# A change to a kernel

A Trainium2 kernel in Tile for eight cores. Each change is traced through the code before it is run; then its result is given, and at the end why.

## The inputs

From the reference program:

~~~python
kernel_name = 'mk_macaron_d1_jaxref_r8_b718cc'
~~~

The reference program's inputs, by name, type and shape, before any split over the cores:

~~~text
L0_attn_x: bfloat16 [8, 256, 128]
L0_attn_W_q: bfloat16 [128, 128]
L0_attn_W_k: bfloat16 [128, 128]
L0_attn_W_v: bfloat16 [128, 128]
L0_attn_W_o: bfloat16 [128, 128]
L0_ffn_gate_w: bfloat16 [8, 128]
L0_ffn_shared_gate: bfloat16 [256, 128]
L0_ffn_shared_up: bfloat16 [256, 128]
L0_ffn_shared_down: bfloat16 [128, 256]
L0_ffn_r_gate: bfloat16 [8, 256, 128]
L0_ffn_r_up: bfloat16 [8, 256, 128]
L0_ffn_r_down: bfloat16 [8, 128, 256]
~~~

## The kernel

This version passes the check below. Lines that stand in the diff are not repeated here, as marked.

~~~python
import math
import numpy as np
from concourse import mybir
A = mybir.AluOpType
F = mybir.ActivationFunctionType
X = mybir.AxisListType.X
BF = mybir.dt.bfloat16
F16 = mybir.dt.float16
F32 = mybir.dt.float32
U32 = mybir.dt.uint32
# ... lines 11 to 18 stand in the diff
    import ml_dtypes
    d = np.arange(H) % 8
    freq = np.exp(-math.log(10000.0) * (2.0 * (d // 2)) / 8.0)
    col = np.arange(256)
    pos = 2 * (col % 128) + col // 128
    ang = freq[:, None] * pos[None, :]
    c = np.cos(ang)
# ... lines 26 to 37 stand in the diff
    pass
def kernel(tc, ins, outs):
    nc = tc.nc
    V, S, P, T = nc.vector, nc.scalar, nc.gpsimd, nc.tensor
    out = outs[0]
    bf_np, f32_np = _tables()
    id_d = nc.inline_tensor(bf_np[0], name="mk_const_id")
    cb_d = nc.inline_tensor(bf_np[1], name="mk_const_cs")
    cf_d = nc.inline_tensor(f32_np, name="mk_const_f32")
    with tc.sbuf_pool(name="w", bufs=1) as wp:
        k = Ctx()
# ... lines 49 to 55 stand in the diff
        sgn = wt("sgn", [128, 2, 128])
        sun = wt("sun", [128, 2, 128])
        sdn = wt("sdn", [128, 256])
        wn = wt("wn", [128, 4, 128])
        sgT = wt("sgT", [128, 1, 256])
        suT = wt("suT", [128, 1, 256])
        sdT = wt("sdT", [128, 2, 128])
        rgT = wt("rgT", [128, 1, 2048])
        ruT = wt("ruT", [128, 1, 2048])
        rdT = wt("rdT", [128, 2, 1024])
        wT = wt("wT", [128, 4, 128])
        xin = ins["L0_attn_x"][:, :, :].rearrange("b t h -> (b t) h")
        nc.sync.dma_start(out=k.x[:], in_=xin.rearrange("(p j) h -> p j h", j=2))
        def tr(t, ap):
            nc.sync.dma_start_transpose(out=t[:], in_=ap)
        tr(ruT, ins["L0_ffn_r_up"][:, :, :].rearrange("e f h -> (e f) h"))
        tr(rgT, ins["L0_ffn_r_gate"][:, :, :].rearrange("e f h -> (e f) h"))
# ... lines 73 to 338 stand in the diff
            )
            cc.wait_inc(recv, 16, acquire=[every[:]])
        nc.sync.dma_start(out=out[:, :, :].rearrange("r (p j) h -> p r (j h)", j=2), in_=every[:])
~~~

## The check

Each version is built for the chip and then run in the instruction-level simulator with its race detector on. The run must end, and the outputs must be finite and agree with the reference within bounds. A version can fail by a data race, a semaphore race, a deadlock, NaN or inf, wrong values, a read of memory that it has not written, or a refusal by the build. The simulator fills memory that was never written with NaN and refuses most reads of bytes that still belong to an earlier tile. Tile gives a tile its slot at its first write; tiles of one tag take their slots in the order in which the code first writes them, while other ready work may be reordered; a deadlock over slots is found when the kernel is built.

## Change 1, to the kernel above

~~~diff
--- before.py
+++ after.py
@@ -11,8 +11,9 @@
 H = 128
 NE = 8
 EPS = 1e-5
-SHIFT = 8.0
-QCLAMP = 100.0
+SAFE = (70.0 * 8.0**0.5) ** 2
+GROUPS = [list(range(8))]
+ET = mybir.EngineType
 def input_shard_spec():
     return {"L0_attn_x": (("core_a", "core_b", "hbm"), None, None)}
 def _tables():
@@ -26,12 +27,16 @@
     s = np.sin(ang) * np.where(d % 2 == 0, -1.0, 1.0)[:, None]
     sc = 8.0**-0.25
     cs = np.stack([c * sc, c * sc, s * sc, s * sc], axis=1).reshape(H, 4 * 256)
+    i = np.arange(H)
     ident = np.eye(H)
-    bf = (ident.astype(ml_dtypes.bfloat16), cs.astype(ml_dtypes.bfloat16))
+    swap = np.eye(H)[i ^ 1]
+    block = (i[:, None] // 8 == i[None, :] // 8).astype(np.float64)
+    idt = np.concatenate([ident, swap, block], axis=1)
+    bf = (idt.astype(ml_dtypes.bfloat16), cs.astype(ml_dtypes.bfloat16))
     jm = np.zeros((H, 4))
     for j in range(4):
         jm[:, j] = (np.arange(H) % 32) // 8 == j
-    f32 = np.concatenate([np.arange(H)[:, None], np.full((H, 1), -SHIFT), jm, np.zeros((H, 2))], axis=1)
+    f32 = np.concatenate([np.arange(H)[:, None], np.zeros((H, 1)), jm, np.zeros((H, 2))], axis=1)
     f32[:, 6:8] = -0.5
     return bf, f32.astype(np.float32)
 class Ctx:
@@ -49,7 +54,7 @@
         def wt(name, shape, dt=BF):
             return wp.tile(shape, dt, name=name)
         k.x = wt("x", [128, 2, H])
-        idt = wt("idt", [128, 128])
+        idt = wt("idt", [128, 384])
         cb = wt("cb", [128, 1024])
         cf = wt("cf", [128, 8], F32)
         gw = wt("gw", [8, H])
@@ -73,266 +78,417 @@
         tr(rdT, ins["L0_ffn_r_down"][:, :, :].rearrange("e h f -> (e h) f"))
         nc.scalar.dma_start(out=idt[:], in_=id_d[:, :])
         nc.scalar.dma_start(out=gw[:], in_=ins["L0_ffn_gate_w"][:, :])
+        P.dma_start(out=cf[:], in_=cf_d[:, :])
         nc.scalar.dma_start(out=sgn[:], in_=ins["L0_ffn_shared_gate"][:, :].rearrange("(f p) h -> p f h", p=128))
         nc.scalar.dma_start(out=sun[:], in_=ins["L0_ffn_shared_up"][:, :].rearrange("(f p) h -> p f h", p=128))
-        P.dma_start(out=cf[:], in_=cf_d[:, :])
-        P.dma_start(out=sdn[:], in_=ins["L0_ffn_shared_down"][:, :])
+        nc.scalar.dma_start(out=sdn[:], in_=ins["L0_ffn_shared_down"][:, :])
         for i, w in enumerate("qkvo"):
-            P.dma_start(out=wn[:, i], in_=ins["L0_attn_W_" + w][:, :])
-        P.dma_start(out=cb[:], in_=cb_d[:, :])
-        ident = idt[:]
+            nc.sync.dma_start(out=wn[:, i], in_=ins["L0_attn_W_" + w][:, :])
+        nc.sync.dma_start(out=cb[:], in_=cb_d[:, :])
+        ident = idt[:, 0:128]
+        swap = idt[:, 128:256]
+        block = idt[:, 256:384]
         ctab = cb[:, 0:512].rearrange("p (a t) -> p a t", a=2)
         stab = cb[:, 512:1024].rearrange("p (a t) -> p a t", a=2)
         iotap = cf[:, 0:1]
         jmask = cf[:, 2:6]
-        shift = cf[:, 1:2]
         mhalf = cf[:, 6:8]
-        wqT, wkT, wvT, woT = (wT[:, i : i + 1] for i in range(4))
-        iota = wt("iota", [128, 1024], F16)
-        P.iota(iota[:], pattern=[[1, 1024]], base=0, channel_multiplier=0, allow_small_or_imprecise_dtypes=True)
+        wqT, wkT, wvT, woT = (wT[:, i] for i in range(4))
+        junk = wt("junk", [128, 512])
+        V.memset(junk[:], 0.0)
         ones = wt("ones", [128, 128])
         V.memset(ones[:], 1.0)
         vaug = wt("vaug", [128, 2, 16, 9])
         V.memset(vaug[:], 1.0)
+        iota = wt("iota", [128, 1024], F16)
+        P.iota(iota[:], pattern=[[1, 1024]], base=0, channel_multiplier=0, allow_small_or_imprecise_dtypes=True)
         gwT = wt("gwT", [128, 8])
         nsg = wt("nsg", [128, 8], F32)
+        gwc = wt("gwc", [8, 128], F32)
+        gws = wt("gws", [8, 1], F32)
+        gwn = wt("gwn", [8, 2, 128])
+        gwT2 = wt("gwT2", [128, 2, 8])
+        wog = wt("wog", [128, 2, 8])
         wsw = wt("wsw", [128, 2, 128])
-        def prep_weights(pp):
-            p1 = pp.tile([128, 4, 128], BF, name="pw1", tag="xe", bufs=2)
-            for f in range(2):
-                T.transpose(p1[:, f], sgn[:, f], ident)
-                T.transpose(p1[:, 2 + f], sun[:, f], ident)
-            S.copy(sgT[:, 0], p1[:, 0:2].rearrange("p a b -> p (a b)"))
-            S.copy(suT[:, 0], p1[:, 2:4].rearrange("p a b -> p (a b)"))
-            p2 = pp.tile([128, 6, 128], BF, name="pw2", tag="xe", bufs=2)
+        m8b = wt("m8b", [128, 2, 8], F32)
+        ixb_ = wt("ixb_", [128, 2, 8], U32)
+        def warm(dst, n):
+            for _ in range(n):
+                T.matmul(dst, lhsT=ident, rhs=junk[:], start=True, stop=True, skip_group_check=True)
+        def stats(sp, xt, n):
+            st = sp.tile([128, 2, 6], F32, name=f"st{n}")
+            mv = sp.tile([128, 2, 2], F32, name=f"mv{n}")
+            rs = sp.tile([128, 2], F32, name=f"rs{n}")
+            nmr = sp.tile([128, 2], F32, name=f"nmr{n}")
+            ve = sp.tile([128, 2], F32, name=f"ve{n}")
+            for j in range(2):
+                V.bn_stats(st[:, j], xt[:, j])
+            for j in range(2):
+                V.bn_aggr(mv[:, j], st[:, j])
+            V.tensor_scalar(ve[:], mv[:, :, 1], EPS, None, A.add)
+            P.tensor_tensor(rs[:], ve[:], mhalf, A.pow)
+            return mv, rs, nmr
+        def normed(sp, xt, mv, rs, nmr, n):
+            y = sp.tile([128, 2, H], BF, name=f"y{n}")
+            V.scalar_tensor_tensor(nmr[:], mv[:, :, 0], -1.0, rs[:], A.mult, A.mult)
+            for j in range(2):
+                S.activation(y[:, j], xt[:, j], F.Identity, bias=nmr[:, j : j + 1], scale=rs[:, j : j + 1])
+            return y
+        def pick(lg, m8, ix):
+            for j in range(2):
+                V.max(m8[:, j], lg[:, j])
+            for j in range(2):
+                V.max_index(ix[:, j], m8[:, j], lg[:, j])
+        def ffn(xt, n, out_dt):
+            first = n == 1
+            with tc.sbuf_pool(name=f"f{n}", bufs=1) as sp, tc.psum_pool(name=f"fp{n}", bufs=1, reuse_waits="tile") as pp:
+                def ps(name, tag, shape, dt=F32):
+                    bufs = {"misc": 1, "xe": 2, "gu": 4, "acc": 1}[tag]
+                    return pp.tile(shape, dt, name=f"{name}{n}", tag=tag, bufs=bufs)
+                def sb(name, shape, dt=BF):
+                    return sp.tile(shape, dt, name=f"{name}{n}")
+                acc = ps("acc", "acc", [128, 2, 256])
+                accf = acc[:].rearrange("p j t -> p (j t)")
+                if first:
+                    m8, ix = sb("m8", [128, 2, 8], F32), sb("ix", [128, 2, 8], U32)
+                    warm(accf, 5)
+                    px = ps("px", "xe", [128, 2, 128], BF)
+                    xT = sb("xT", [128, 2, 128])
+                    for j in range(2):
+                        T.transpose(px[:, j], xt[:, j], ident)
+                    S.copy(xT[:], px[:])
+                    pg = ps("pg", "misc", [128, 8], BF)
+                    T.transpose(pg[:], gw[:], ident[0:8, 0:8])
+                else:
+                    m8, ix = m8b, ixb_
+                mv, rs, nmr = stats(sp, xt, n)
+                if first:
+                    V.tensor_copy(gwT[:], pg[:])
+                    lg = ps("lg", "gu", [128, 3, 8])
+                    for j in range(2):
+                        T.matmul(lg[:, j], lhsT=xT[:, j], rhs=gwT[:], start=True, stop=True)
+                    T.matmul(lg[:, 2], lhsT=ones[:], rhs=gwT[:], start=True, stop=True)
+                    L = sb("L", [128, 2, 8], F32)
+                    V.tensor_scalar(nsg[:], lg[:, 2], -1.0, None, A.mult)
+                    for j in range(2):
+                        V.scalar_tensor_tensor(L[:, j], nsg[:], mv[:, j, 0:1], lg[:, j], A.mult, A.add)
+                    pick(L, m8, ix)
+                key = sb("key", [128, 2], F32)
+                idf = sb("idf", [128, 2], F32)
+                z = sb("z", [128, 2], F32)
+                th = sb("th", [128, 2], F32)
+                rss = sb("rss", [128, 2], F32)
+                D = sb("D", [128, 2, 1024])
+                V.tensor_scalar(key[:], ix[:, :, 0], 128.0, iotap, A.mult, A.add)
+                def onehot(q, j):
+                    c = slice(q * 512, q * 512 + 512)
+                    V.tensor_scalar(D[:, j, c], iota[:, c], key[:, j : j + 1], None, A.is_equal)
+                onehot(0, 0)
+                onehot(0, 1)
+                V.tensor_tensor(z[:], m8[:, :, 0], rs[:], A.mult)
+                S.activation(th[:], z[:], F.Tanh, scale=0.5)
+                y = normed(sp, xt, mv, rs, nmr, n)
+                onehot(1, 0)
+                onehot(1, 1)
+                V.scalar_tensor_tensor(rss[:], th[:], 1.0, rs[:], A.add, A.mult)
+                ys = sb("ys", [128, 2, H])
+                for j in range(2):
+                    V.tensor_scalar(ys[:, j], xt[:, j], mv[:, j, 0:1], rss[:, j : j + 1], A.subtract, A.mult)
+                if first:
+                    p1 = ps("p1", "gu", [128, 4, 128], BF)
+                    for f in range(2):
+                        T.transpose(p1[:, f], sgn[:, f], ident)
+                        T.transpose(p1[:, 2 + f], sun[:, f], ident)
+                    S.copy(sgT[:, 0], p1[:, 0:2].rearrange("p a b -> p (a b)"))
+                    S.copy(suT[:, 0], p1[:, 2:4].rearrange("p a b -> p (a b)"))
+                warm(accf, 4)
+                pT = ps("pT", "misc", [128, 2, 128], BF)
+                yT = sb("yT", [128, 2, 128])
+                for j in range(2):
+                    T.transpose(pT[:, j], y[:, j], ident)
+                S.copy(yT[:], pT[:])
+                yTf = yT[:].rearrange("p j t -> p (j t)")
+                xe = sb("xe", [128, NE, 2, 128])
+                def gather(q):
+                    for j in range(2):
+                        pe = ps("pe", "xe", [128, 4, 128])
+                        T.matmul(pe[:], lhsT=ys[:, j], rhs=D[:, j, q * 512 : q * 512 + 512], start=True, stop=True)
+                        dst = xe[:, q * 4 : q * 4 + 4, j]
+                        if j == 0:
+                            S.activation(dst, pe[:], F.Copy, scale=0.5)
+                        else:
+                            V.tensor_scalar(dst, pe[:], 0.5, None, A.mult)
+                gather(0)
+                gather(1)
+                V.tensor_copy(idf[:], ix[:, :, 0])
+                dg = sb("dg", [128, 2, 128])
+                for j in range(2):
+                    V.tensor_scalar(dg[:, j], ident, idf[:, j : j + 1], None, A.mult)
+                gs = ps("gs", "gu", [128, 2, 256])
+                us = ps("us", "gu", [128, 2, 256])
+                for f in range(2):
+                    T.matmul(gs[:, f], lhsT=sgT[:, 0, f * 128 : f * 128 + 128], rhs=yTf, start=True, stop=True)
+                for f in range(2):
+                    T.matmul(us[:, f], lhsT=suT[:, 0, f * 128 : f * 128 + 128], rhs=yTf, start=True, stop=True)
+                ss = sb("ss", [128, 2, 256])
+                us_ = sb("us_", [128, 2, 256])
+                hs = sb("hs", [128, 2, 256])
+                S.activation(ss[:], gs[:], F.Silu)
+                S.copy(us_[:], us[:])
+                P.tensor_tensor(hs[:], ss[:], us_[:], A.mult)
+                def expand(w, f):
+                    t = ps("r", "gu", [128, 256])
+                    for e in range(NE):
+                        c = e * 256 + f * 128
+                        T.matmul(
+                            t[:], lhsT=w[:, 0, c : c + 128], rhs=xe[:, e].rearrange("p j t -> p (j t)"),
+                            start=(e == 0), stop=(e == NE - 1),
+                        )
+                    return t
+                ixs = sb("ixs", [128, 256])
+                M = sb("M", [128, NE, 256])
+                h = sb("h", [128, 2, 256])
+                sg = sb("sg", [128, 2, 256])
+                hm = sb("hm", [128, NE, 2, 256])
+                def down(w, lh, last=False):
+                    for j in range(2):
+                        T.matmul(
+                            acc[:, j, 0:128], lhsT=lh[:, j * 128 : j * 128 + 128], rhs=w,
+                            start=down.first, stop=last, skip_group_check=True,
+                        )
+                        down.first = False
+                down.first = True
+                order = [0, 1, 6, 2, 3, 4, 7, 5]
+                pool_e = (6, 7)
+                for f in range(2):
+                    g = expand(rgT, f)
+                    S.activation(sg[:, f], g[:], F.Silu)
+                    if f == 0:
+                        ixb = ps("ixb", "misc", [128, 2, 128])
+                        for j in range(2):
+                            T.matmul(ixb[:, j], lhsT=ones[:], rhs=dg[:, j], start=True, stop=True)
+                        V.tensor_copy(ixs[:], ixb[:].rearrange("p j t -> p (j t)"))
+                        for e in range(NE):
+                            V.tensor_scalar(M[:, e], ixs[:], float(e), None, A.is_equal)
+                    u = expand(ruT, f)
+                    if f == 1:
+                        if first:
+                            prep_late(ps)
+                        for fs in range(2):
+                            down(sdT[:, fs], hs[:, fs])
+                        for e in range(NE):
+                            down(rdT[:, 0, e * 128 : e * 128 + 128], hm[:, e, 0])
+                    V.tensor_tensor(h[:, f], sg[:, f], u[:], A.mult)
+                    for e in order:
+                        eng = P if e in pool_e else V
+                        eng.tensor_tensor(hm[:, e, f], h[:, f], M[:, e], A.mult)
+                for e in order:
+                    down(rdT[:, 1, e * 128 : e * 128 + 128], hm[:, e, 1], e == order[-1])
+                if first:
+                    finish_late()
+                xo = wt(f"xo{n}", [128, 2, H], out_dt)
+                for j in range(2):
+                    V.scalar_tensor_tensor(xo[:, j], acc[:, j, 0:128], 0.5, xt[:, j], A.mult, A.add)
+            return xo
+        late = {}
+        def prep_sd(ps):
+            pass
+        def prep_late(ps):
+            p2 = ps("p2", "xe", [128, 6, 128], BF)
+            p3 = ps("p3", "xe", [128, 2, 128])
             for f in range(2):
                 T.transpose(p2[:, f], sdn[:, f * 128 : f * 128 + 128], ident)
             for i in range(4):
                 T.transpose(p2[:, 2 + i], wn[:, i], ident)
+            for i in range(2):
+                T.matmul(p3[:, i], lhsT=wn[:, i], rhs=swap, start=True, stop=True)
             S.copy(sdT[:], p2[:, 0:2])
-            S.copy(wT[:], p2[:, 2:6])
-        def prep_swap():
+            late.update(p2=p2, p3=p3)
+        def finish_late():
+            S.copy(wT[:], late["p2"][:, 2:6])
+            S.copy(wsw[:], late["p3"][:])
+        def gate_late(pp):
+            V.tensor_reduce(gws[:], gw[:], X, A.add)
+            V.tensor_scalar(gws[:], gws[:], 1.0 / H, None, A.mult)
+            V.tensor_scalar(gwc[:], gw[:], gws[:], None, A.subtract)
+            V.tensor_copy(gwn[:, 0], gwc[:])
+            V.tensor_tensor(gwn[:, 1], gwc[:], gwn[:, 0], A.subtract)
+            pg = pp.tile([128, 2, 8], BF, name="pg2", tag="m", bufs=2)
             for i in range(2):
-                src = wT[:, i].rearrange("p (m two) -> p m two", two=2)
-                dst = wsw[:, i].rearrange("p (m two) -> p m two", two=2)
-                for b in range(2):
-                    P.tensor_copy(dst[:, :, b], src[:, :, 1 - b])
-        def layernorm(sp, xt, n):
-            st = sp.tile([128, 2, 6], F32, name=f"st{n}")
-            mv = sp.tile([128, 2, 2], F32, name=f"mv{n}")
-            ve = sp.tile([128, 2], F32, name=f"ve{n}")
-            rs = sp.tile([128, 2], F32, name=f"rs{n}")
-            y = sp.tile([128, 2, H], BF, name=f"y{n}")
-            for j in range(2):
-                V.bn_stats(st[:, j], xt[:, j])
-            for j in range(2):
-                V.bn_aggr(mv[:, j], st[:, j])
-            P.tensor_scalar(ve[:], mv[:, :, 1], EPS, None, A.add)
-            P.tensor_tensor(rs[:], ve[:], mhalf, A.pow)
-            for j in range(2):
-                V.tensor_scalar(y[:, j], xt[:, j], mv[:, j, 0:1], rs[:, j : j + 1], A.subtract, A.mult)
-            return mv, rs, y
-        def transpose2(sp, pp, y, n, tag, bufs=1):
-            ps = pp.tile([128, 2, 128], BF, name=f"psT{n}", tag=tag, bufs=bufs)
-            yT = sp.tile([128, 2, 128], BF, name=f"yT{n}")
-            for j in range(2):
-                T.transpose(ps[:, j], y[:, j], ident)
-            V.tensor_copy(yT[:], ps[:])
-            return yT
-        def ffn(xt, n, out_dt):
-            xT_raw = None
-            with tc.sbuf_pool(name=f"f{n}", bufs=1) as sp, tc.psum_pool(name=f"fp{n}", bufs=1, reuse_waits="tile") as pp:
-                def ps(name, tag, bufs, shape, dt=F32):
-                    return pp.tile(shape, dt, name=name, tag=tag, bufs=bufs)
-                if n == 1:
-                    pg = ps("pg", "misc", 2, [128, 8], BF)
-                    T.transpose(pg[:], gw[:], ident[0:8, 0:8])
-                    V.tensor_copy(gwT[:], pg[:])
-                    ps8 = ps("ps8", "misc", 2, [128, 8])
-                    T.matmul(ps8[:], lhsT=ones[:], rhs=gwT[:], start=True, stop=True)
-                    V.tensor_scalar(nsg[:], ps8[:], -1.0, None, A.mult)
-                    px = ps("px", "misc", 2, [128, 2, 128], BF)
-                    xT_raw = sp.tile([128, 2, 128], BF, name="xT")
-                    for j in range(2):
-                        T.transpose(px[:, j], xt[:, j], ident)
-                    S.copy(xT_raw[:], px[:])
-                mv, rs, y = layernorm(sp, xt, n)
-                yT = transpose2(sp, pp, y, n, "misc", 2)
-                if n == 1:
-                    prep_weights(pp)
-                lg = ps(f"lg{n}", "misc", 2, [128, 2, 8])
-                L = sp.tile([128, 2, 8], F32, name=f"L{n}")
-                m8 = sp.tile([128, 2, 8], F32, name=f"m8{n}")
-                ix = sp.tile([128, 2, 8], U32, name=f"ix{n}")
-                for j in range(2):
-                    lt = xT_raw[:, j] if xT_raw is not None else yT[:, j]
-                    T.matmul(lg[:, j], lhsT=lt, rhs=gwT[:], start=True, stop=True)
-                if xT_raw is not None:
-                    for j in range(2):
-                        V.scalar_tensor_tensor(L[:, j], nsg[:], mv[:, j, 0:1], lg[:, j], A.mult, A.add)
-                else:
-                    V.tensor_copy(L[:], lg[:])
-                for j in range(2):
-                    V.max(m8[:, j], L[:, j])
-                for j in range(2):
-                    V.max_index(ix[:, j], m8[:, j], L[:, j])
-                key = sp.tile([128, 2], F32, name=f"key{n}")
-                idf = sp.tile([128, 2], F32, name=f"idf{n}")
-                V.tensor_scalar(key[:], ix[:, :, 0], 128.0, iotap, A.mult, A.add)
-                V.tensor_copy(idf[:], ix[:, :, 0])
-                D = sp.tile([128, 2, 1024], BF, name=f"D{n}")
-                dg = sp.tile([128, 2, 128], BF, name=f"dg{n}")
-                for j in range(2):
-                    V.tensor_scalar(D[:, j], iota[:], key[:, j : j + 1], None, A.is_equal)
-                for j in range(2):
-                    V.tensor_scalar(dg[:, j], ident, idf[:, j : j + 1], None, A.mult)
-                ixb = ps(f"ixb{n}", "misc", 2, [128, 2, 128])
-                for j in range(2):
-                    T.matmul(ixb[:, j], lhsT=ones[:], rhs=dg[:, j], start=True, stop=True)
-                ixs = sp.tile([128, 256], BF, name=f"ixs{n}")
-                V.tensor_copy(ixs[:], ixb[:].rearrange("p j t -> p (j t)"))
-                M = sp.tile([128, NE, 256], BF, name=f"M{n}")
-                for e in range(NE):
-                    V.tensor_scalar(M[:, e], ixs[:], float(e), None, A.is_equal)
-                z = sp.tile([128, 2], F32, name=f"z{n}")
-                sc = sp.tile([128, 2], F32, name=f"sc{n}")
-                if xT_raw is not None:
-                    V.tensor_tensor(z[:], m8[:, :, 0], rs[:], A.mult)
-                else:
-                    V.tensor_copy(z[:], m8[:, :, 0])
-                S.activation(sc[:], z[:], F.Tanh, scale=0.5)
-                V.tensor_scalar(sc[:], sc[:], 0.5, 0.5, A.mult, A.add)
-                ys = sp.tile([128, 2, H], BF, name=f"ys{n}")
-                for j in range(2):
-                    V.tensor_scalar(ys[:, j], y[:, j], sc[:, j : j + 1], None, A.mult)
-                acc = ps(f"acc{n}", "acc", 1, [128, 2, 128])
-                gs = ps(f"gs{n}", "gu", 3, [128, 2, 256])
-                us = ps(f"us{n}", "gu", 3, [128, 2, 256])
-                yTf = yT[:].rearrange("p j t -> p (j t)")
-                for f in range(2):
-                    T.matmul(gs[:, f], lhsT=sgT[:, 0, f * 128 : f * 128 + 128], rhs=yTf, start=True, stop=True)
-                for f in range(2):
-                    T.matmul(us[:, f], lhsT=suT[:, 0, f * 128 : f * 128 + 128], rhs=yTf, start=True, stop=True)
-                ss = sp.tile([128, 2, 256], BF, name=f"ss{n}")
-                hs = sp.tile([128, 2, 256], BF, name=f"hs{n}")
-                S.activation(ss[:], gs[:], F.Silu)
-                V.tensor_tensor(hs[:], ss[:], us[:], A.mult)
-                for j in range(2):
-                    for f in range(2):
-                        T.matmul(
-                            acc[:, j], lhsT=hs[:, f, j * 128 : j * 128 + 128], rhs=sdT[:, f],
-                            start=(j == 0 and f == 0), stop=False, skip_group_check=True,
-                        )
-                xe = sp.tile([128, NE, 2, 128], BF, name=f"xe{n}")
-                for q in range(2):
-                    for j in range(2):
-                        pe = ps(f"pe{n}", "xe", 2, [128, 4, 128])
-                        T.matmul(pe[:], lhsT=ys[:, j], rhs=D[:, j, q * 512 : q * 512 + 512], start=True, stop=True)
-                        S.copy(xe[:, q * 4 : q * 4 + 4, j], pe[:])
-                u = ps(f"u{n}", "gu", 3, [128, 2, 256])
-                for e in range(NE):
-                    for f in range(2):
-                        c = e * 256 + f * 128
-                        T.matmul(
-                            u[:, f], lhsT=ruT[:, 0, c : c + 128], rhs=xe[:, e].rearrange("p j t -> p (j t)"),
-                            start=(e == 0 and f == 0), stop=(e == NE - 1), skip_group_check=True,
-                        )
-                h = sp.tile([128, 2, 256], BF, name=f"h{n}")
-                sg = sp.tile([128, 2, 256], BF, name=f"sg{n}")
-                for f in range(2):
-                    g = ps(f"g{n}", "gu", 3, [128, 256])
-                    for e in range(NE):
-                        c = e * 256 + f * 128
-                        T.matmul(
-                            g[:], lhsT=rgT[:, 0, c : c + 128], rhs=xe[:, e].rearrange("p j t -> p (j t)"),
-                            start=(e == 0), stop=(e == NE - 1),
-                        )
-                    S.activation(sg[:, f], g[:], F.Silu)
-                    V.tensor_tensor(h[:, f], sg[:, f], u[:, f], A.mult)
-                hm = sp.tile([128, NE, 2, 256], BF, name=f"hm{n}")
-                for e in range(NE):
-                    eng = P if e in (2, 5) else V
-                    eng.tensor_tensor(hm[:, e], h[:], M[:, e, None, :].broadcast_to([128, 2, 256]), A.mult)
-                order = [0, 1, 3, 4, 2, 6, 7, 5]
-                for e in order:
-                    for j in range(2):
-                        for f in range(2):
-                            T.matmul(
-                                acc[:, j], lhsT=hm[:, e, f, j * 128 : j * 128 + 128], rhs=rdT[:, f, e * 128 : e * 128 + 128],
-                                start=False, stop=(e == order[-1] and f == 1), skip_group_check=True,
-                            )
-                xo = wt(f"xo{n}", [128, 2, H], out_dt)
-                V.scalar_tensor_tensor(xo[:], acc[:], 0.5, xt[:], A.mult, A.add)
-            return xo
+                T.transpose(pg[:, i], gwn[:, i], ident[0:8, 0:8])
+            V.tensor_copy(gwT2[:], pg[:])
+            pw = pp.tile([128, 8], F32, name="pwog", tag="m", bufs=2)
+            for i in range(2):
+                T.matmul(pw[:], lhsT=wn[:, 3], rhs=gwT2[:, i], start=(i == 0), stop=(i == 1))
+            V.tensor_copy(wog[:, 0], pw[:])
+            V.tensor_tensor(wog[:, 1], pw[:], wog[:, 0], A.subtract)
         def attn(xt):
             n = 2
             with tc.sbuf_pool(name="at", bufs=1) as sp, tc.psum_pool(name="ap", bufs=1, reuse_waits="tile") as pp:
-                t1 = sp.tile([128, 2, 256], BF, name="t1")
-                t2 = sp.tile([128, 2, 256], BF, name="t2")
-                q = sp.tile([128, 2, 256], BF, name="qk")
-                qc = sp.tile([128, 2, 256], BF, name="qc")
-                km = sp.tile([128, 4, 256], BF, name="km")
-                E = sp.tile([128, 4, 4, 2, 256], BF, name="E")
-                a = sp.tile([128, 2, H], BF, name="a")
-                mv, rs, y = layernorm(sp, xt, n)
-                yT = transpose2(sp, pp, y, n, "m", 2)
+                def sb(name, shape, dt=BF):
+                    return sp.tile(shape, dt, name=f"a_{name}")
+                def ps(name, tag, shape, dt=F32):
+                    return pp.tile(shape, dt, name=f"p_{name}", tag=tag, bufs={"s": 3, "m": 2}[tag])
+                t1, t2, q, sq = (sb(nm, [128, 2, 256]) for nm in ("t1", "t2", "q", "sq"))
+                km = sb("km", [128, 4, 256])
+                E = sb("E", [128, 4, 4, 2, 256])
+                a = sb("a", [128, 2, H])
+                mv, rs, nmr = stats(sp, xt, n)
+                y = normed(sp, xt, mv, rs, nmr, n)
+                pT = ps("yT", "m", [128, 2, 128], BF)
+                yT = sb("yT", [128, 2, 128])
+                pab = ps("pab", "s", [128, 2, 2, 256])
+                warm(pab[:, 0].rearrange("p a b -> p (a b)"), 3)
+                for j in range(2):
+                    T.transpose(pT[:, j], y[:, j], ident)
+                    V.tensor_copy(yT[:, j], pT[:, j])
                 yTf = yT[:].rearrange("p j t -> p (j t)")
-                pab = pp.tile([128, 2, 2, 256], F32, name="pab", tag="s", bufs=3)
                 for i, w in enumerate((wqT, wkT)):
-                    T.matmul(pab[:, 0, i], lhsT=w[:, 0], rhs=yTf, start=True, stop=True)
+                    T.matmul(pab[:, 0, i], lhsT=w, rhs=yTf, start=True, stop=True)
                 for i in range(2):
                     T.matmul(pab[:, 1, i], lhsT=wsw[:, i], rhs=yTf, start=True, stop=True)
-                pv = pp.tile([128, 2, 128], F32, name="pv", tag="m", bufs=2)
-                for j in range(2):
-                    T.matmul(pv[:, j], lhsT=yT[:, j], rhs=wvT[:, 0], start=True, stop=True)
+                pv = ps("pv", "m", [128, 2, 128])
+                for j in range(2):
+                    T.matmul(pv[:, j], lhsT=yT[:, j], rhs=wvT, start=True, stop=True)
+                S.activation(sq[:], pab[:, 0], F.Square)
+                n2 = ps("n2", "m", [128, 2, 256])
+                T.matmul(n2[:].rearrange("p a t -> p (a t)"), lhsT=block, rhs=sq[:].rearrange("p a t -> p (a t)"), start=True, stop=True)
+                S.copy(vaug[:, :, :, 0:8], pv[:].rearrange("p j (h d) -> p j h d", d=8))
                 V.tensor_tensor(t1[:], ctab, pab[:, 0], A.mult)
                 V.tensor_tensor(t2[:], stab, pab[:, 1], A.mult)
+                nm2 = sb("nm2", [128, 2], F32)
+                pr = sb("pr", [128, 1], F32)
+                bad = sb("bad", [128, 1])
+                jms = sb("jms", [128, 4], F32)
+                V.tensor_reduce(nm2[:], n2[:], X, A.max)
                 V.tensor_tensor(q[:], t1[:], t2[:], A.add)
-                V.tensor_scalar(qc[:], q[:], QCLAMP, -QCLAMP, A.min, A.max)
+                V.tensor_tensor(pr[:], nm2[:, 0:1], nm2[:, 1:2], A.mult)
+                V.scalar_tensor_tensor(jms[:], pr[:].broadcast_to([128, 4]), SAFE, jmask, A.is_le, A.mult)
                 for j in range(4):
-                    V.tensor_scalar(km[:, j], qc[:, 1], jmask[:, j : j + 1], None, A.mult)
-                V.tensor_copy(vaug[:, :, :, 0:8], pv[:].rearrange("p j (h d) -> p j h d", d=8))
-                o = pp.tile([128, 2, 16, 9], F32, name="o", tag="m", bufs=2)
-                first = True
-                for j in range(4):
-                    for gp in range(2):
-                        st = pp.tile([128, 2, 2, 256], F32, name="st", tag="s", bufs=3)
-                        for i in range(2):
-                            for gg in range(2):
-                                r = 32 * (2 * gp + gg)
+                    V.tensor_scalar(km[:, j], q[:, 1], jms[:, j : j + 1], None, A.mult)
+                V.tensor_scalar(bad[:], pr[:], SAFE, None, A.is_le)
+                o = ps("o", "m", [128, 2, 16, 9])
+                begun = [True]
+                def scores(j, gp):
+                    st = ps("st", "s", [128, 2, 2, 256])
+                    for i in range(2):
+                        for gg in range(2):
+                            r = 32 * (2 * gp + gg)
+                            T.matmul(
+                                st[:, gg, i], lhsT=km[r : r + 32, j, i * 128 : i * 128 + 128],
+                                rhs=q[r : r + 32, 0], start=True, stop=True, tile_position=(r, 0),
+                            )
+                    S.activation(E[:, j, 2 * gp : 2 * gp + 2], st[:], F.Exp)
+                def values(j, gp):
+                    for gg in range(2):
+                        g = 2 * gp + gg
+                        for lt in range(2):
+                            for i in range(2):
                                 T.matmul(
-                                    st[:, gg, i], lhsT=km[r : r + 32, j, i * 128 : i * 128 + 128],
-                                    rhs=qc[r : r + 32, 0], start=True, stop=True, tile_position=(r, 0),
+                                    o[:, lt, 4 * g + j], lhsT=E[:, j, g, i, lt * 128 : lt * 128 + 128],
+                                    rhs=vaug[:, i, 4 * g + j], start=begun[0], stop=(i == 1), skip_group_check=True,
                                 )
-                        S.activation(E[:, j, 2 * gp : 2 * gp + 2], st[:], F.Exp, bias=shift)
-                        for gg in range(2):
-                            g = 2 * gp + gg
-                            for lt in range(2):
-                                for i in range(2):
-                                    T.matmul(
-                                        o[:, lt, 4 * g + j], lhsT=E[:, j, g, i, lt * 128 : lt * 128 + 128],
-                                        rhs=vaug[:, i, 4 * g + j], start=first, stop=(i == 1), skip_group_check=True,
-                                    )
-                                    first = False
-                ri = sp.tile([128, 2, 16], F32, name="ri")
+                                begun[0] = False
+                units = [(j, gp) for j in range(4) for gp in range(2)]
+                for u in range(2):
+                    scores(*units[u])
+                hi = sb("xhi", [128, 2, 128])
+                lo = sb("xlo", [128, 2, 128])
+                xT = sb("xT", [128, 4, 128])
+                flag = sb("flag", [1, 1], mybir.dt.int32)
+                for u in range(8):
+                    if u + 2 < 8:
+                        scores(*units[u + 2])
+                    if u == 0:
+                        gate_late(pp)
+                    if u == 2:
+                        pf = ps("flag", "m", [1, 1])
+                        T.matmul(pf[:], lhsT=bad[:], rhs=ones[:, 0:1], start=True, stop=True)
+                        V.tensor_scalar(flag[:], pf[:], 128.0, None, A.subtract)
+                    if u == 3:
+                        V.tensor_copy(hi[:], xt[:])
+                        V.tensor_tensor(lo[:], xt[:], hi[:], A.subtract)
+                        px = ps("px", "m", [128, 4, 128], BF)
+                        for j in range(2):
+                            T.transpose(px[:, j], hi[:, j], ident)
+                            T.transpose(px[:, 2 + j], lo[:, j], ident)
+                        V.tensor_copy(xT[:], px[:])
+                    values(*units[u])
+                lg = ps("lg", "m", [128, 2, 8])
+                lgf = [True]
+                def lmm(j, lhsT, rhs, stop=False):
+                    T.matmul(lg[:, j], lhsT=lhsT, rhs=rhs, start=lgf[0], stop=stop, skip_group_check=True)
+                    lgf[0] = False
+                for j in range(2):
+                    lmm(j, xT[:, j], gwT2[:, 0])
+                    lmm(j, xT[:, j], gwT2[:, 1])
+                    lmm(j, xT[:, 2 + j], gwT2[:, 0])
+                ri = sb("ri", [128, 2, 16], F32)
                 V.reciprocal(ri[:], o[:, :, :, 8])
                 V.tensor_tensor(
                     a[:].rearrange("p j (h d) -> p j h d", d=8), o[:, :, :, 0:8],
                     ri[:, :, :, None].broadcast_to([128, 2, 16, 8]), A.mult,
                 )
-                aT = transpose2(sp, pp, a, "a", "m", 2)
-                po = pp.tile([128, 2, 128], F32, name="pwo", tag="m", bufs=2)
-                for j in range(2):
-                    T.matmul(po[:, j], lhsT=aT[:, j], rhs=woT[:, 0], start=True, stop=True)
+                rv = nc.values_load(flag[:], min_val=-128, max_val=0)
+                with tc.If(rv < 0):
+                    exact(sb, ps, q, a)
+                pT = ps("aT", "s", [128, 2, 128], BF)
+                aT = sb("aT", [128, 2, 128])
+                for j in range(2):
+                    T.transpose(pT[:, j], a[:, j], ident)
+                V.tensor_copy(aT[:], pT[:])
+                po = ps("wo", "s", [128, 2, 128])
+                for j in range(2):
+                    T.matmul(po[:, j], lhsT=aT[:, j], rhs=woT, start=True, stop=True)
+                for j in range(2):
+                    lmm(j, aT[:, j], wog[:, 0])
+                    lmm(j, aT[:, j], wog[:, 1], True)
                 xo = wt("x2", [128, 2, H], F32)
-                V.tensor_tensor(xo[:], xt[:], po[:], A.add)
+                for j in range(2):
+                    V.tensor_tensor(xo[:, j], xt[:, j], po[:, j], A.add)
+                pick(lg, m8b, ixb_)
             return xo
-        x1 = ffn(k.x, 1, F32)
-        prep_swap()
-        x2 = attn(x1)
-        x3 = ffn(x2, 3, BF)
+        def exact(sb, ps, q, a):
+            km = sb("xkm", [128, 4, 256])
+            o = sb("xo", [128, 2, 16, 9], F32)
+            nm = sb("xnm", [128, 1], F32)
+            pr = sb("xpr", [128, 2, 128])
+            prT = sb("xprT", [128, 2, 128])
+            ri = sb("xri", [128, 2, 16], F32)
+            for j in range(4):
+                V.tensor_scalar(km[:, j], q[:, 1], jmask[:, j : j + 1], None, A.mult)
+            for lt in range(2):
+                for j in range(4):
+                    for g in range(4):
+                        hd = 4 * g + j
+                        st = ps("xst", "s", [128, 256])
+                        T.matmul(
+                            st[:], lhsT=q[32 * g : 32 * g + 32, 0, lt * 128 : lt * 128 + 128],
+                            rhs=km[32 * g : 32 * g + 32, j], start=True, stop=True, tile_position=(32 * g, 0),
+                        )
+                        V.tensor_reduce(nm[:], st[:], X, A.max, negate=True)
+                        S.activation(pr[:], st[:].rearrange("p (i t) -> p i t", i=2), F.Exp, bias=nm[:])
+                        pt = ps("xpt", "s", [128, 2, 128], BF)
+                        for i in range(2):
+                            T.transpose(pt[:, i], pr[:, i], ident)
+                        V.tensor_copy(prT[:], pt[:])
+                        po = ps("xpo", "s", [128, 9])
+                        for i in range(2):
+                            T.matmul(po[:], lhsT=prT[:, i], rhs=vaug[:, i, hd], start=(i == 0), stop=(i == 1))
+                        V.tensor_copy(o[:, lt, hd], po[:])
+            V.reciprocal(ri[:], o[:, :, :, 8])
+            V.tensor_tensor(
+                a[:].rearrange("p j (h d) -> p j h d", d=8), o[:, :, :, 0:8],
+                ri[:, :, :, None].broadcast_to([128, 2, 16, 8]), A.mult,
+            )
+        with tc.manual_schedule(engines={ET.PE, ET.Activation, ET.DVE, ET.Pool}):
+            x1 = ffn(k.x, 1, F32)
+            x2 = attn(x1)
+            x3 = ffn(x2, 3, BF)
+            gate = P.nop()
+        tc.hold_ready_signals(GROUPS, gate.ins)
         every = wt("every", [128, 8, 256])
-        with tc.collective(replica_groups=[list(range(8))], shared_outs=[every[:]], sems=1) as cc:
+        with tc.collective(replica_groups=GROUPS, shared_outs=[every[:]], sems=1) as cc:
             (recv,) = cc.sems
             cc.remote_dma_broadcast_einops(
                 every[:], x3[:].rearrange("p j h -> p (j h)"), remote_sem=recv, repeat="R p f -> S p R f"
~~~

### Trace

1. Hunks in order.
   - Constants: `SHIFT` and `QCLAMP` go; `SAFE`, `GROUPS`, `ET` come.
   - `_tables`: `idt` becomes [128,384] (identity, swap, block); column 1 of the f32 table becomes zero.
   - SBUF tile `idt` grows to [128,384].
   - Loads move between the gpsimd, scalar and sync queues; new tiles `junk`, `gwc`, `gws`, `gwn`, `gwT2`, `wog`, `m8b`, `ixb_`.
   - `ffn`: PSUM tags misc 1, xe 2, gu 4, acc 1; expert halves are worked per `f`; warm matmuls are added.
   - `attn`: tags s 3, m 2; unshifted exp with a norm guard, an early router, and a conditional `exact`.
   - Tail: a manual schedule on four engines, then a Pool `nop` and `hold_ready_signals`.

2. Tables and loads. The three [128,128] blocks give 384 columns, and `ident`, `swap`, `block` slice 0:128, 128:256, 256:384. `shift` has no reader left. Every moved DMA keeps its shape and destination, and none needs a cast that it lacked. All of `idt`, `gw`, `cf`, `sdn`, `cb` and each slice `wn[:, i]` still have exactly one writer.

3. PSUM space. In `ffn`, `acc` is 2·256·4 = 2048 B, one bank; `pe` is 4·128·4 = 2048 B; `gs` and `us` are 2048 B; `p2` is 6·128·2 = 1536 B. Banks: 1+2+4+1 = 8. In `attn`, an s tile is 4096 B, two banks, so 3·2+2 = 8. `n2` is 2048 B. Both fit exactly.

4. Do the slots in `ffn` close under program order? For n=1, gu is first written as `lg`, `p1`, `gs`, `us`, then g0, u0, g1, u1. g0 takes the slot of `lg`, last read by the `L` line; u0 that of `p1`, read by the `sgT`/`suT` copies; g1 and u1 those of `gs` and `us`, read by `ss` and `us_`. All these readers stand earlier in their engine's order.
   - xe: `px`, four `pe`, `p2`, `p3`; the third `pe` waits for the ACT read of the first, and ACT has only the `yT` copy and earlier work before it.
   - misc: `pg`, `pT`, `ixb`; readers `gwT`, `yT` precede. No cycle.

5. Does the interleaving across engines close? PE reaches `ixb` after g0 and waits for `dg`, which DVE issues right after the gathers. DVE's `h[:, 0]` waits for u0, which PE issues after `ixb`; `ixs` and `M` stand before `h` on DVE. At f=1, PE runs g1, u1, the late transposes, then `down(sdT...)`, which waits for `S.copy(sdT[:], ...)`; ACT has only `sg[:, 1]` before it, and that waits for g1. Closed.

6. Accumulation in `acc`. The warm matmuls write all 512 columns with start. The first `down` (j=0) has start=True; on the Trainium skill's PSUM page that clears the bits of the whole bank and keeps the data. j=1 without start finds clear bits and overwrites. Later downs add. The order is `sdT` twice, eight experts at f=0, eight at f=1. `order[-1]` is 5, the last; stop falls there. The reads take `acc[:, j, 0:128]` only, so the warm columns 128:256 never leave. Correct.

7. FFN arithmetic. `rss` = (tanh+1)·rs, so `ys` is twice the sigmoid-weighted normal value, and both gather copies multiply by 0.5. `key` reaches 7·128+127 = 1023, inside `iota`. `normed` forms x·rs − mean·rs. `hs` on Pool reads `ss` and `us_`, both SBUF; `hm` on Pool reads `h` and `M`, SBUF. No Pool operand is in PSUM.

8. Late weights. `p3` is wn[:, i].T @ swap, that is the transposed weight with column o taken from o^1: the former pair swap. `finish_late` writes `wT` and `wsw` before `attn` reads them. `wT[:, i]` is now [128,128], and the uses drop the extra index.

9. Slots of tag m in `attn`. First writes: yT, pv, n2, then `gate_late` at u=0 gives pg2 and pwog before `values` writes `o`; then flag, px, lg. pg2 takes the slot of pv, pwog that of n2, `o` that of pg2 after the `gwT2` copy. `o` lives to the `V.tensor_tensor` after the reciprocal. Does px then find a slot? Flag takes pwog's; px the one that flag leaves after its tensor_scalar read; lg the one of px. With slots taken from the free ones this runs. A strict two-way rotation would hand px the slot of `o` and block, since later `values` follow px on PE; but allocation comes from a free pool, so px gets the released slot.

10. Slots of tag s. pab, st0, st1, then st2 at u=0 needs pab released: `sq`, `t1`, `t2` are its last readers, all earlier in order. st3 at u=1 needs the exp of st0. The last at u=5 is st7. The tiles aT and wo, and the three per trip of `exact`, find slots freed by exps or copies. ACT and DVE both read bank 0 of `pab`; Tile orders same-bank accesses of two engines.

11. Guard. `n2` holds the squared norm per head of 8 partitions, and rotation keeps norms. Score bound: sqrt(39200)/sqrt(8) = 70; exp(70) is about 2.5e30, and 256 of them stay finite in fp32. A head outside the bound gets `jms` 0, so its scores are 0, and `bad` sums below 128, making `flag` negative. `exact` then rewrites `a` with max subtraction. Its SBUF tiles are written before they are read inside the branch, and after the branch only `a` is read, already written outside it.

12. Is `flag` legal? `bad` [128,1] against ones[:, 0:1] gives [1,1]; subtracting 128 gives 0 in the ordinary case, an int32 write to SBUF. Its load lies after the write and the range −128..0 holds.

13. Router of block 3. `gwc` subtracts each row's mean, so x·gwc·rs equals the logit on the normalized x. `lg` adds hi·g0 + hi·g1 + lo·g0, then aT·wog, where wog = wn[:,3].T @ gwT2 matches aT·woT projected on the gate. Its first lmm starts and clears the bank; j=1 overwrites; later ones add, with the other matmuls in other banks. `pick` has one PSUM input per instruction. `m8b` and `ixb_` are written before `ffn(x2, 3)`; `z` multiplies by `rs`. Splitting keeps argmax close to fp32.

14. Tail. The `nop` stands after all Pool work; each core's ready signals wait for it. Nothing in the compute waits for a peer, so no cycle forms. The Trainium skill notes that a trailing nop is not a completion signal, but `every` is a fresh tile with no local access before, and the broadcast depends on `x3` as data.

15. Forecast. No fault was met. The riskiest new access is px in tag m while `o` is open; it closes by `V.tensor_scalar(flag[:], pf[:], 128.0, ...)` releasing the other slot. The residual risk is the conditional inside the manual schedule and the slot choice. A pass is expected.

Verdict before the run: it passes the check (chance of passing: 75 in 100).

### Result

The version passed the check.

## Why change 1 passed

A near version read memory that it had not written, or went out of bounds:

~~~text
concourse.bass_interp.WorkerFailure: Worker process crashed during simulation: 1 (exit code 1), 2 (exit code 1), 3 (exit code 1), 4 (exit code 1), 5 (exit code 1), 6 (exit code 1), 7 (exit code 1), 8 (exit code 1)
Worker 1 raised RuntimeError: Attempt to read data for sbuf tensor sdT_108 (id: 17) accessed memory that's uninitialized
(The other workers' errors are in this exception's `raised`, and on stderr.)
~~~

From that version to this one:

~~~diff
--- before.py
+++ after.py
@@ -275,4 +275,6 @@
                         if first:
                             prep_late(ps)
+                        for fs in range(2):
+                            down(sdT[:, fs], hs[:, fs])
                         for e in range(NE):
                             down(rdT[:, 0, e * 128 : e * 128 + 128], hm[:, e, 0])
@@ -281,7 +283,4 @@
                         eng = P if e in pool_e else V
                         eng.tensor_tensor(hm[:, e, f], h[:, f], M[:, e], A.mult)
-                    if f == 0:
-                        for fs in range(2):
-                            down(sdT[:, fs], hs[:, fs])
                 for e in order:
                     down(rdT[:, 1, e * 128 : e * 128 + 128], hm[:, e, 1], e == order[-1])
~~~

The place most easily broken is the shared expert's down projection in block 1. `sdT` gets its only write from `S.copy(sdT[:], p2[:, 0:2])` inside `prep_late(ps)`, which runs at `f == 1` when `first` is true.

The passing version issues `down(sdT[:, fs], hs[:, fs])` directly after `prep_late(ps)`, so the copy is traced before the matmuls that read it, and Tile makes the matmuls wait for the copy.

The near version issued those two calls under `if f == 0:`, at the end of the first trip. `prep_late` had not been reached, and no other line writes `sdT`. The matmuls read memory that nothing had written yet, and the message says so: "sbuf tensor sdT_108 (id: 17) accessed memory that's uninitialized". Block 1 is the likely place, since block 3 runs after the write; the message does not name the instruction.

The deciding rule comes from the code and the message: a dependency tracked from the access history can only wait for a write that the code issues earlier.

The move also keeps `acc` right. The first `down` still carries start=True, now from `sdT` at `f == 1`, and every `rdT` matmul follows it.

On a chip. No chip run of this version is shown, and a pass in the simulator leaves that open.

The trace in hindsight. The forecast was right. Step 5 decided it: it put the late transposes and `S.copy(sdT[:], ...)` ahead of `down(sdT...)` at f=1, and step 6 has the matching order in `acc`. Its "`sdT` twice" counts calls of `down`, each of which issues two matmuls, one per `j`. Step 15 ranked `px` in tag m as riskiest, while the near version broke on `sdT`. The result settles the doubts over the slot choice in tag m and over the conditional's build within the manual schedule; whether `exact` was entered is not shown. Step 9 rested on the builder's free-slot allocation.

To carry over. When a weight's preparation is moved late into a loop that is unrolled in program order, check that each reader of the prepared tile is issued after that trip's write on the first use, not only on later blocks.
